# A change to a kernel

A Trainium2 kernel in raw Bass. Each change is traced through the code before it is run; then its result is given, and at the end why.

## The inputs

The reference program's inputs, by name, type and shape:

~~~text
x: float32 [6250, 128]
src: int32 [206250]
dst: int32 [206250]
edge_attr_128: float32 [206250, 128]
L0_gnn_w_self: float32 [128, 128]
L0_gnn_b_self: float32 [128]
L0_gnn_w_neigh: float32 [128, 128]
L0_gnn_b_neigh: float32 [128]
L1_gnn_u: float32 [64, 64]
L1_gnn_W1: float32 [256, 256]
L1_gnn_b1: float32 [256]
L1_gnn_W2: float32 [256, 256]
L1_gnn_b2: float32 [256]
L1_gnn_W3: float32 [448, 256]
L1_gnn_b3: float32 [256]
L1_gnn_W4: float32 [256, 128]
L1_gnn_b4: float32 [128]
L2_gnn_We: float32 [128, 128]
L2_gnn_be: float32 [128]
L2_gnn_W1: float32 [256, 128]
L2_gnn_b1: float32 [128]
L2_gnn_W2: float32 [128, 128]
L2_gnn_b2: float32 [128]
L3_gnn_W: float32 [128, 128]
L3_gnn_att_src: float32 [1, 4, 32]
L3_gnn_att_dst: float32 [1, 4, 32]
L3_gnn_bias: float32 [128]
L3_gnn_gamma: float32 [128]
L3_gnn_beta: float32 [128]
~~~

## The kernel

This version passes the check below. Parts that the changes do not touch are left out, as marked.

~~~python
from collections import namedtuple
from contextlib import ExitStack
import numpy as np
import concourse.bass as bass
from concourse import mybir
F32 = mybir.dt.float32
I32 = mybir.dt.int32
FR = mybir.dt.float32r
BF = mybir.dt.bfloat16
ALU = mybir.AluOpType
ACT = mybir.ActivationFunctionType
AX = mybir.AxisListType
P = 128
G = 4
BIG = 3.0e38
HROW = 132
HB = 136
S = 7
# ... lines 19 to 26 stand in the diff
    lo, hi = [], []
    for b in range(nb):
        ends = []
        for d, sign in ((b * P, -1), (min((b + 1) * P, n_nodes), 1)):
# ... lines 31 to 33 left out
        lo.append(max(0, int(ends[0] // P)))
        hi.append(min(nt, int(-(-ends[1] // P))))
    lo[0], hi[-1] = 0, nt
    first = [min(b for b in range(nb) if lo[b] <= t < hi[b]) for t in range(nt)]
    last = [max(b for b in range(nb) if lo[b] <= t < hi[b]) for t in range(nt)]
    return nb, nt, lo, hi, first, last
# ... lines 40 to 42 left out
def weave(n_places, opens, n_steps):
    at, line = [[] for _ in range(n_places)], []
    for i in range(n_places):
        line += [(b, k) for b in opens.get(i, []) for k in range(n_steps)]
        if line:
            at[i].append(line.pop(0))
    at[-1] += line
    return at
def tails(opens, offs, near, far):
    at, begun = {}, {}
    for p in sorted(opens):
        for b in opens[p]:
            begun[b] = max(p, begun.get(b - 1, -far) + near, begun.get(b - 2, -far) + far)
            for k, o in enumerate(offs):
                at.setdefault(begun[b] + o, []).append((b, k))
    return at
class Serial:
    def __init__(self, tick, own, idle):
        self.tick, self.own, self.idle = tick, own, idle
        self.at, self.gone, self.steps = 16, 0, 0
    def on(self, e):
        e.wait_ge(self.tick, self.at)
        self.at, self.steps = self.at + 16, self.steps + 1
# ... lines 66 to 70 left out
    def loop(self, nc, n, steps, gathers, body):
        at, gone, before = self.at, self.gone, self.steps
        with nc.Fori(0, n) as i:
            self.at, self.gone = i * (16 * steps) + at, i * (16 * gathers) + gone
            body(i)
        assert self.steps == before + steps
        self.at, self.gone, self.steps = at + 16 * n * steps, gone + 16 * n * gathers, before + n * steps
def build(nc, n_nodes, n_edges, n_rand, a, out):
    NB, NT, LO, HI, FIRST, LAST = plan(n_nodes, n_edges, n_rand)
    NS, B0, B1 = groups(NT, FIRST, LAST)
    NG = NT // G
    NTP = -(-NT // P)
# ... lines 83 to 86 left out
    ND = 5
    NU = 4
    CMID = S * NB // 2
    CB = 6
    NCB = -(-NB // CB)
    THIRD = -(-NB // 3)
# ... lines 93 to 98 stand in the diff
    SLO = [min(s for s in range(NS) if B0[s] <= b <= B1[s]) for b in range(NB)]
    SHI = [max(s for s in range(NS) if B0[s] <= b <= B1[s]) for b in range(NB)]
    LASTS = {}
    for b in range(NB):
        LASTS.setdefault(SHI[b], []).append(b)
    ctx = ExitStack()
    with ctx:
        def sb(name, shape, dt=F32, c=ctx):
            return c.enter_context(nc.sbuf_tensor(name, shape, dt))
        def sem(name):
            return ctx.enter_context(nc.semaphore(name))
# ... lines 110 to 118 left out
        atab = nc.dram_tensor("atab", [NS * P, NB * SL], BF)
        src = sb("src", [P, NT], I32)
        slot = sb("slot", [P, NS * GT])
        node = sb("node", [P, NS])
        xs = sb("xs", [P, NB, P])
# ... lines 124 to 126 left out
        iob = sb("iob", [P, P], BF)
        ioc = sb("ioc", [P, S * NB], BF)
        iota = sb("iota", [P, 256])
        npcol = sb("npcol", [P, NB])
        oh2 = sb("oh2", [P, ND, 256])
# ... lines 132 to 162 left out
        sd = sb("sd", [P, 2])
        small = sb("small", [P, 64])
        flag = sb("flag", [P, 8])
        flagi = sb("flagi", [1, 1], I32)
# ... lines 167 to 172 stand in the diff
        A, SUM = bank[0:2], bank[2:4]
        BT, BO = bank[6], bank[7]
        def heads(x):
            return x.rearrange("p (h c) -> p h c", h=4)
        def slots_of(s, i):
            return oh[:, s % 2, SL * i:SL * i + SL]
        def slots_all(s):
# ... lines 180 to 186 stand in the diff
        s_mid = sem("s_mid")
        s_tick, s_own, s_idle = sem("s_tick"), sem("s_own"), sem("s_idle")
        pre = ExitStack()
        w2 = sb("w2", [P, 2, 256], c=pre)
        w3c = sb("w3c", [64, 256], c=pre)
        u0 = sb("u0", [64, 1], c=pre)
        l2e = sb("l2e", [P, P], c=pre)
# ... lines 194 to 200 stand in the diff
        place = sb("place", [P, GT], c=pre)
        mid = sb("mid", [P, S * NB], c=pre)
# ... lines 203 to 212 stand in the diff
            (w2[:, :, :], a["L1_W2T"].rearrange("(c p) n -> p c n", p=P)),
            (w3[:, :, :], a["L1_W3"][0:384, :].rearrange("(c p) n -> p c n", p=P)),
            (w3c[:, :], a["L1_W3"][384:448, :]),
            (w4[:, :, :], a["L1_W4"].rearrange("(c p) n -> p c n", p=P)),
# ... lines 217 to 234 left out
        def prep_pool(e):
# ... lines 236 to 246 left out
            e.iota(mid[:, :], pattern=[[1, S * NB]], base=-CMID, channel_multiplier=0,
# ... lines 248 to 250 left out
            e.affine_select(out=mine[:, :], in_=mine[:, :], compare_op=ALU.is_ge, fill=0.0, base=0,
                            pattern=[[-S, GT]], channel_multiplier=1).then_inc(s_const, 1)
            e.wait_ge(s_const, 9)
            e.affine_select(out=mine[:, :], in_=mine[:, :], compare_op=ALU.is_ge, fill=0.0, base=S - 1,
                            pattern=[[S, GT]], channel_multiplier=-1).then_inc(s_const, 1)
            e.iota(place[:, :], pattern=[[-S, GT]], base=0, channel_multiplier=1,
# ... lines 257 to 261 left out
            s4 = sel[:, :, :].rearrange("q h (i j) -> q h i j", j=S)
            e.affine_select(out=s4, in_=s4, compare_op=ALU.not_equal, fill=1.0, base=0,
                            pattern=[[-1, 4], [-4, GT], [0, S]], channel_multiplier=1).then_inc(s_const, 1)
        def prep_sync(e):
            e.dma_start(d_cur, a["dstT"]).then_inc(s_idx, 16)
# ... lines 267 to 271 left out
            e.dma_start(xs[:, :, :], a["x_pad"].rearrange("(b p) f -> p b f", p=P)).then_inc(s_x, 16)
            e.dma_start(src[:, :], a["srcT"]).then_inc(s_src, 16)
            for o, i in WEIGHTS:
                i = i.rearrange("(o n) -> o n", o=1) if len(i.shape) == 1 else i
# ... lines 276 to 338 stand in the diff
            e.tensor_copy(flagi[:, :], bank[0][0:1, 0:1]).then_inc(s_prep_v, 1)
        def prep_tensor(e):
            e.wait_ge(s_const, 4)
            e.wait_ge(s_w, W_ALL)
# ... lines 343 to 348 left out
            e.matmul(bank[2][:, 0:128], l2e[:, :], l2w1[:, 1, :], start=True, stop=True).then_inc(s_prep_t, 1)
            e.matmul(bank[3][:, 0:128], cols[:, 2:3].broadcast_to([P, P]), l2w1[:, 1, :], start=True,
                     stop=True).then_inc(s_prep_t, 1)
            for m in range(2):
# ... lines 353 to 370 stand in the diff
            e.activation(b2w3[:, :], BO[0:1, 0:256], ACT.Copy).then_inc(s_prep_a, 1)
            e.wait_ge(s_prep_t, 4)
            e.activation(wew[:, :], bank[2][:, 0:128], ACT.Copy).then_inc(s_prep_a, 1)
            e.wait_ge(s_prep_t, 5)
            e.activation(bew[:, :], bank[3][:, 0:128], ACT.Copy).then_inc(s_prep_a, 1)
            e.wait_ge(s_prep_t, 7)
            e.activation(cols[:, 4:6], bank[4][:, 0:2], ACT.Copy).then_inc(s_prep_a, 1)
        with nc.Block() as block:
            block.gpsimd(prep_pool)
            block.sync(prep_sync)
            block.vector(prep_vector)
            block.tensor(prep_tensor)
            block.scalar(prep_scalar)
        pre.close()
        strays = nc.values_load(flagi[0:1, 0:1], min_val=0, max_val=5 * P)
        def expected():
            s_eat = [sem(f"s_eat{i}") for i in range(NEA)]
            d0 = Dense(*(sem(f"s_{n}0") for n in Dense._fields))
            s_oh1, s_node1, s_sum1, s_kept1, s_add1, s_oh3, s_node3, s_sum3, s_kept3, s_add3 = (
                sem(f"s_{n}{i}") for i in (1, 3) for n in ("oh", "node", "sum", "kept", "add"))
            s_ones0, s_mean0, s_turn0, s_turned0, s_lin0, s_norm0, s_root0, s_tx0, s_xT0, s_p0, s_pO0 = (
                sem(f"s_{n}0") for n in ("ones", "mean", "turn", "turned", "lin", "norm", "root", "tx", "xT", "p", "pO"))
            s_mean1, s_turn1, s_turned1, s_hid1, s_hidden1, s_lin1, s_norm1, s_root1, s_tx1, s_xT1, s_y1, s_yout1 = (
                sem(f"s_{n}1") for n in ("mean", "turn", "turned", "hid", "hidden", "lin", "norm", "root", "tx", "xT", "y",
                                         "yout"))
            s_store0 = [sem(f"s_store0_{i}") for i in range(2)]
            s_part2 = [sem(f"s_part2_{i}") for i in range(NAT)]
            s_split2, s_full2v, s_full2a, s_sum2, s_low2, s_kept2, s_node2, s_add2, s_clear2 = (
                sem(f"s_{n}2") for n in ("split", "full_v", "full_a", "sum", "low", "kept", "node", "add", "clear"))
            s_in2, s_turn2, s_hid2, s_lin2, s_norm2, s_root2, s_tx2, s_xT2, s_h2, s_hout2 = (
                sem(f"s_{n}2") for n in ("in", "turn", "hid", "lin", "norm", "root", "tx", "xT", "h", "hout"))
            v3, a3 = sem("s_post3_v"), sem("s_post3_a")
            s_ptab, s_htab, s_out = (sem(f"s_{n}") for n in ("ptab", "htab", "out"))
            s_mlp, s_edge, s_relu = (sem(f"s_{n}") for n in ("mlp", "edge", "relu"))
# ... lines 405 to 416 stand in the diff
            ohT = sb("ohT", [P, P], c=l3)
            away = sb("away", [P, P], c=l3)
            rT = sb("rT", [G * GT, P], c=l3)
# ... lines 420 to 431 left out
            l3.close()
            gathering.close()
            halves2 = ExitStack()
            yhl = sb("yhl", [P, NB, 256], FR, c=halves2)
            adj = sb("adj", [P, 3, THIRD * SL], FR, c=halves2)
            adjb = sb("adjb", [P, NAT, THIRD * SL], BF, c=halves2)
            over = sb("over", [P, 2, CB * P], c=halves2)
            halves2.close()
# ... lines 440 to 456 stand in the diff
                if layer == 1:
                    return s_row[i], 64 * (gi // NR1 + 1)
                before = len(range(i, NG, NR1)) if i < NR1 else 0
# ... lines 460 to 468 left out
            def slot_hots(e, s, s_oh, s_sum):
                if s >= 2:
                    e.wait_ge(s_sum, END[s - 2] + 1)
                e.tensor_tensor(slots_all(s), iota[:, 0:S].unsqueeze(1).broadcast_to([P, GT, S]),
                                slot[:, GT * s:GT * s + GT].unsqueeze(2).broadcast_to([P, GT, S]),
                                ALU.is_equal).then_inc(s_oh, 1)
            def node_hots(e, s, s_node, s_add, n, added):
                if s >= n:
                    e.wait_ge(s_add, added)
                e.tensor_scalar(oh2[0:SL, s % n, 0:wide(s)], iota[0:SL, 0:wide(s)], node[0:SL, s:s + 1], None,
                                ALU.is_equal).then_inc(s_node, 1)
            def keep(e, s, w, s_sum, s_add, s_kept, added):
                e.wait_ge(s_sum, END[s] + 1)
                if s >= ND:
                    e.wait_ge(s_add, added)
                e.activation(held[0:SL, s % ND, 0:w], SUM[s % 2][0:SL, 0:w], ACT.Copy).then_inc(s_kept, 1)
# ... lines 485 to 489 left out
            def add_nodes(e, b, w, c0, s_node, s_kept, per, s_read, reads, s_add):
                e.wait_ge(s_node, SHI[b] + 1)
                e.wait_ge(s_kept, per * (SHI[b] + 1))
                if b:
                    e.wait_ge(s_read, reads * b)
                for s in range(SLO[b], SHI[b] + 1):
                    c = (b - B0[s]) * P
                    m = e.matmul(acc1(b, w), oh2[0:SL, s % ND, c:c + P], held[0:SL, s % ND, c0:c0 + w], start=s == SLO[b],
                                 stop=s == SHI[b])
                m.then_inc(s_add, 1)
            def places(lag, offs, near, far):
# ... lines 501 to 506 left out
                at = tails({END[s] + lag + GT + 1: bs for s, bs in LASTS.items()}, offs, near, far)
                return max(at) + 1, hots, nodes, keeps, adds, at
            def codes(e, d, s):
                n = END[s] - GT * s + 1
                c = slice(GT * s, GT * s + n)
                if s:
                    e.wait_ge(d.code, 5 * s)
                e.tensor_scalar(gint[:, 0, 0:n], src[:, c], P - 1, None, ALU.bitwise_and).then_inc(d.code, 1)
                e.tensor_scalar(gint[:, 1, 0:n], src[:, c], 7, None, ALU.arith_shift_right).then_inc(d.code, 1)
                if s >= 2:
                    e.wait_ge(d.hot, 2 * (END[s - 2] + 1))
                e.wait_ge(d.code, 5 * s + 2)
                e.tensor_copy(low[:, s % 2, 0:n], gint[:, 0, 0:n]).then_inc(d.code, 1)
                e.scalar_tensor_tensor(out=code[:, s % 2, 0:n], in0=gint[:, 1, 0:n], scalar=float(S), in1=slot[:, c],
                                       op0=ALU.mult, op1=ALU.add).then_inc(d.code, 1)
                e.wait_ge(d.code, 5 * s + 4)
                e.tensor_scalar(code[:, s % 2, 0:n], code[:, s % 2, 0:n], -float(CMID), None, ALU.add).then_inc(d.code, 1)
            def dense_hots(e, d, q):
# ... lines 525 to 528 left out
                if q < NT:
                    s, i = q // GT, q % GT
                    if i == 0:
                        e.wait_ge(d.code, 5 * s + 5)
                    if q >= NU:
                        e.wait_ge(d.adj, q - NU + 1)
                    e.tensor_scalar(hotU[:, q % NU, :], iob[:, :], low[:, s % 2, i:i + 1], None, ALU.is_equal).then_inc(
                        d.hot, 1)
                    e.tensor_scalar(hotV[:, q % NU, 0:S * NB], ioc[:, :], code[:, s % 2, i:i + 1], None,
                                    ALU.is_equal).then_inc(d.hot, 1)
            def dense_blank(e, d, q):
                n = END[NS - 1] - GT * (NS - 1) + 1
                if q == NT and n < GT:
                    e.wait_ge(d.sum, NS - 2)
                    e.wait_ge(s_store0[(NS - 1) % 2], 16 * ((NS - 1) // 2))
                    e.memset(AT[(NS - 1) % 2][:, :, S * n:SL], 0.0).then_inc(d.blank, 1)
            def dense_counts(e, d, q):
                if 1 <= q <= NT:
                    t = q - 1
                    s, i = t // GT, t % GT
                    e.wait_ge(d.adj, t + 1)
                    if i == 0 and s >= 2:
                        e.wait_ge(d.sum, s - 1)
# ... lines 552 to 568 stand in the diff
                    if q >= 3:
# ... lines 570 to 576 stand in the diff
                        e.wait_ge(d.count, END[g] + 1)
# ... lines 578 to 586 stand in the diff
            N0, _, NODES0, KEEPS0, ADDS0, W0 = places(
                GT, (8, 14, 20, 26, 32, 33, 34, 35, 36, 42, 48, 54, 60, 62), GT, 64)
            def vector_post0(e, b, k):
                n, d, x, o = 5 * b, nd[:, b, :], xs[:, b, :], tail1(b)
                if k == 0:
                    e.wait_ge(d0.add, b + 1)
                    m = 6 * b
                    e.tensor_copy(d[:, 0:1], acc1(b, 129)[:, 128:129]).then_inc(s_mean0, 1)
                    e.wait_ge(s_mean0, m + 1)
                    e.tensor_scalar(d[:, 2:3], d[:, 0:1], 1.0, None, ALU.max).then_inc(s_mean0, 1)
                    e.tensor_scalar(d[:, 1:2], d[:, 0:1], 1.0, None, ALU.min).then_inc(s_mean0, 1)
                    e.tensor_scalar(d[:, 3:4], d[:, 0:1], 0.0, -BIG, ALU.is_equal, ALU.mult).then_inc(s_mean0, 1)
                    e.wait_ge(s_mean0, m + 2)
                    e.reciprocal(d[:, 2:3], d[:, 2:3]).then_inc(s_mean0, 1)
                    if b:
                        e.wait_ge(s_turn0, b)
                    e.wait_ge(s_mean0, m + 5)
                    e.tensor_scalar(mS[:, 0:128], acc1(b, 129)[:, 0:128], d[:, 2:3], None, ALU.mult).then_inc(s_mean0, 1)
# ... lines 605 to 615 left out
                elif k == 8:
                    e.wait_ge(s_norm0, n + 4)
                    e.tensor_scalar(x, r[:, :], mv[:, 0:1], sd[:, 1:2], ALU.subtract, ALU.mult).then_inc(s_norm0, 1)
            def scalar_post0(e, b, k):
                o = tail1(b)
                if k == 2:
# ... lines 622 to 624 left out
                    e.activation(tS[:, 0:2, :], o[:, 0:256].rearrange("p (c n) -> p c n", c=2), ACT.Copy).then_inc(
# ... lines 626 to 629 left out
                elif k == 10:
# ... lines 631 to 633 left out
                    e.activation(xT[:, 0, :], o[:, 0:128], ACT.Copy).then_inc(s_xT0, 1)
                elif k == 12:
# ... lines 636 to 638 left out
                    e.activation(pO[:, :], o[:, 0:256], ACT.Copy).then_inc(s_pO0, 1)
# ... lines 640 to 642 left out
            def tensor_post0(e, b, k):
                x, o = xs[:, b, :], tail1(b)
                if k == 1:
                    e.wait_ge(s_mean0, 6 * b + 6)
# ... lines 647 to 656 left out
                elif k == 9:
                    e.wait_ge(s_norm0, 5 * b + 5)
                    e.transpose(o[:, 0:128], x, ident[:, :]).then_inc(s_tx0, 1)
                elif k == 11:
# ... lines 661 to 683 stand in the diff
                        vector_post0(e, b, k)
            def scalar0(e):
# ... lines 686 to 701 stand in the diff
            N1, HOTS1, NODES1, KEEPS1, ADDS1, W1 = places(
                LAG1, (8, 14, 20, 26, 32, 38, 44, 45, 46, 47, 48, 54, 60, 66, 72), GT, 64)
            MLP = bank[1], bank[4], bank[5]
            def pool1(e):
                e.wait_ge(s_ptab, 16 * NB)
                for p in range(2):
                    e.wait_ge(s_store0[p], 16 * len(range(p, NS, 2)))
# ... lines 709 to 713 left out
            def sync1(e):
                e.wait_ge(s_ptab, 16 * NB)
                for p in range(2):
                    e.wait_ge(s_store0[p], 16 * len(range(p, NS, 2)))
# ... lines 718 to 726 left out
            def vector_post1(e, b, k):
                n, x = 5 * b, xs[:, b, :]
# ... lines 729 to 747 left out
                elif k == 10:
                    e.wait_ge(s_norm1, n + 4)
                    e.tensor_scalar(x, r[:, :], mv[:, 0:1], sd[:, 1:2], ALU.subtract, ALU.mult).then_inc(s_norm1, 1)
# ... lines 751 to 754 left out
            def scalar_post1(e, b, k):
                if k == 2:
# ... lines 757 to 759 left out
                    e.activation(tS[:, :, :], tail1(b)[:, 0:384].rearrange("p (c n) -> p c n", c=3), ACT.Copy).then_inc(
                        s_turned1, 1)
                    e.activation(indr[:, :], tail1(b)[0:1, 384:512], ACT.Copy).then_inc(s_turned1, 1)
# ... lines 763 to 772 left out
                elif k == 12:
# ... lines 774 to 776 left out
                    e.activation(xT[:, :, :], tail1(b)[:, 0:256].rearrange("p (c n) -> p c n", c=2), ACT.Copy).then_inc(
                        s_xT1, 1)
            def tensor_post1(e, b, k):
                o = tail1(b)
                if k == 1:
# ... lines 782 to 784 left out
                    e.transpose(o[:, 0:128], xs[:, b, :], ident[:, :])
# ... lines 786 to 788 left out
                elif k == 3:
                    e.wait_ge(s_turned1, 2 * b + 2)
                    for m in range(2):
                        om, c = o[:, m * P:(m + 1) * P], slice(m * P, (m + 1) * P)
# ... lines 793 to 802 left out
                elif k == 11:
                    e.wait_ge(s_norm1, 5 * b + 5)
                    e.wait_ge(s_mean1, 2 * b + 2)
                    e.transpose(o[:, 0:128], xs[:, b, :], ident[:, :])
# ... lines 807 to 809 left out
                    e.matmul(o[:, 0:128], xT[:, 0, :], l2w1[:, 0, :], start=True, stop=False)
                    e.matmul(o[:, 0:128], xT[:, 1, :], wew[:, :], start=False, stop=True).then_inc(s_y1, 1)
            def group1(gi, h=None):
# ... lines 813 to 818 stand in the diff
                    if (q - 3) % 2 == 0 and 0 <= gi < NG:
                        if m % 2 == 0:
                            e.wait_ge(*row_sem(1, gi))
                        e.wait_ge(s_mlp, m + 1)
# ... lines 823 to 826 left out
                    if q in NODES1:
                        node_hots(e, NODES1[q], s_node1, s_add1, ND, B1[max(0, NODES1[q] - ND)] + 1)
                    for b, k in W1.get(q, []):
                        vector_post1(e, b, k)
            def scalar1(e):
                for q in range(N1):
# ... lines 833 to 836 left out
                    if q in KEEPS1:
                        keep(e, KEEPS1[q], 384, s_sum1, s_add1, s_kept1, B1[max(0, KEEPS1[q] - ND)] + 1)
                    for b, k in W1.get(q, []):
                        scalar_post1(e, b, k)
            def tensor1(e):
                e.wait_ge(s_pO0, NB)
                for q in range(N1):
# ... lines 844 to 855 left out
                    if 0 <= t < NT:
# ... lines 857 to 864 left out
                        e.matmul(SUM[s % 2][0:SL, 0:384], slots_of(s, i), rv1[:, t // G % NR1, t % G, :], start=i == 0,
                                 stop=t == END[s]).then_inc(s_sum1, 1)
                    for b in LASTS.get(ADDS1.get(q), []):
                        add_nodes(e, b, 384, 0, s_node1, s_kept1, 1, s_mean1, 2, s_add1)
# ... lines 869 to 874 left out
            def full2(u):
                v = by_vector(u)
                return s_full2v if v else s_full2a, sum(by_vector(w) == v for w in range(u + 1))
# ... lines 878 to 880 left out
            def pool2(e):
                e.wait_ge(s_sum2, 3 * NS)
                e.memset(oh[:, :, :], 0.0).then_inc(s_clear2, 1)
            def sync2(e):
                e.wait_ge(s_sum1, NT)
                e.wait_ge(s_mlp, 2 * NG)
                for u in range(3 * NS):
# ... lines 888 to 890 left out
                    e.dma_start(adjb[:, u % NAT, 0:n], atab[u // 3 * P:(u // 3 + 1) * P, c:c + n]).then_inc(
                        s_part2[u % NAT], 16)
            def part_ready(e, u):
# ... lines 894 to 897 left out
                return adj[:, u % 3, 0:n], adjb[:, u % NAT, 0:n]
            def split2(e, c):
                b = slice(CB * c, min(CB * c + CB, NB))
                y, hi, lo = hs[:, b, 0:128], yhl[:, b, 0:128], yhl[:, b, 128:256]
# ... lines 902 to 905 left out
                e.scalar_tensor_tensor(out=u, in0=y, scalar=SPLIT, in1=y, op0=ALU.mult, op1=ALU.subtract).then_inc(s_split2, 1)
                e.wait_ge(s_split2, 3 * c + 1)
                e.scalar_tensor_tensor(out=hi, in0=y, scalar=SPLIT, in1=u, op0=ALU.mult, op1=ALU.subtract).then_inc(s_split2, 1)
                e.wait_ge(s_split2, 3 * c + 2)
                e.tensor_tensor(lo, y, hi.bitcast(F32), ALU.subtract).then_inc(s_split2, 1)
            def vector_post2(e, b, k):
                n, x, o = 5 * b, xs[:, b, :], tail1(b)
# ... lines 913 to 928 left out
                elif k == 8:
                    e.wait_ge(s_norm2, n + 4)
                    e.tensor_scalar(x, r[:, :], mv[:, 0:1], sd[:, 1:2], ALU.subtract, ALU.mult).then_inc(s_norm2, 1)
            def scalar_post2(e, b, k):
# ... lines 933 to 941 left out
                elif k == 10:
# ... lines 943 to 945 left out
                    e.activation(xT[:, 0, :], o[:, 0:128], ACT.Copy).then_inc(s_xT2, 1)
                elif k == 12:
                    e.wait_ge(s_h2, b + 1)
                    e.activation(hs[:, b, :], o[:, 0:HB], ACT.Copy).then_inc(s_hout2, 1)
# ... lines 950 to 952 left out
            def tensor_post2(e, b, k):
# ... lines 954 to 963 left out
                elif k == 9:
                    e.wait_ge(s_norm2, 5 * b + 5)
                    e.transpose(o[:, 0:128], xs[:, b, :], ident[:, :]).then_inc(s_tx2, 1)
# ... lines 967 to 969 left out
            def vector2(e):
                e.wait_ge(s_sum1, NT)
                for q in range(N2):
                    if q < NCB:
# ... lines 974 to 977 left out
                    if q - 1 in KEEPS2:
# ... lines 979 to 981 left out
                        e.tensor_tensor(h[:, 128:256], SUM[s % 2][0:SL, 0:128], h[:, 0:128], ALU.add).then_inc(s_kept2, 1)
# ... lines 983 to 986 left out
            def scalar2(e):
                e.wait_ge(s_sum1, NT)
                for q in range(N2):
                    for u in FULL2.get(q, []):
                        if not by_vector(u):
                            e.activation(*part_ready(e, u), ACT.Copy).then_inc(s_full2a, 1)
                    if q in KEEPS2:
                        s = KEEPS2[q]
                        e.wait_ge(s_sum2, 3 * s + 3)
                        if s >= ND:
                            e.wait_ge(s_add2, B1[s - ND] + 1)
                        e.activation(held[0:SL, s % ND, 0:128], SUM[s % 2][0:SL, 128:256], ACT.Copy).then_inc(s_low2, 1)
                    for b, k in W2.get(q, []):
                        scalar_post2(e, b, k)
            def tensor2(e):
                e.wait_ge(s_yout1, NB)
                for q in range(N2):
                    g, i = q // GT, q % GT
                    for h in range(NB * i // GT, NB * (i + 1) // GT) if g < NS else ():
# ... lines 1006 to 1010 left out
                        if g == 0 and h % CB == 0:
                            e.wait_ge(s_split2, 3 * (h // CB) + 3)
# ... lines 1013 to 1024 left out
            s_hots, s_pack, s_ohT, s_turn, s_rT, s_spread, s_o2, s_o2T, s_dst, s_top, s_most, s_logit_in, s_logit, s_exp, \
                s_weigh = (sem(f"s_{n}") for n in ("hots", "pack", "ohT", "turn", "rT", "spread", "o2", "o2T", "dst", "top",
# ... lines 1027 to 1032 left out
            def pool3(e):
# ... lines 1034 to 1040 left out
            def sync3(e):
# ... lines 1042 to 1046 left out
            def front3(e, s, k):
# ... lines 1048 to 1065 left out
                elif k == 6:
                    e.wait_ge(s_top, n + 2)
                    e.tensor_reduce(top[0:SL, :], tops[0:SL, :, :], AX.X, ALU.max).then_inc(s_top, 1)
# ... lines 1069 to 1103 left out
                elif k == 14:
# ... lines 1105 to 1107 left out
                    e.tensor_tensor(zl[:, 0:m, :], zl[:, 0:m, :], z[:, 0:m, 4:8], ALU.subtract).then_inc(s_logit, 1)
            def vector_post3(e, b, k):
# ... lines 1110 to 1122 left out
                elif k == 2:
                    e.wait_ge(v3, n + 5)
                    e.tensor_reduce(most, m3[:, :, :].rearrange("p k h -> p h k"), AX.X, ALU.max).then_inc(v3, 1)
                elif k == 3:
                    e.wait_ge(v3, n + 6)
                    e.tensor_tensor(m3[:, :, :], m3[:, :, :], most.unsqueeze(1).broadcast_to([P, 3, 4]), ALU.subtract).then_inc(v3, 1)
# ... lines 1129 to 1163 left out
                elif k == 16:
# ... lines 1165 to 1167 left out
                    e.tensor_scalar(r[:, :], m, mv[:, 0:1], sd[:, 1:2], ALU.subtract, ALU.mult).then_inc(v3, 1)
# ... lines 1169 to 1174 left out
                elif k == 19:
                    e.wait_ge(v3, n + 26)
                    e.scalar_tensor_tensor(out=m, in0=r[:, :], scalar=0.0, in1=xs[:, b, :], op0=ALU.max,
# ... lines 1178 to 1182 left out
                elif k == 23:
# ... lines 1184 to 1186 left out
                    e.tensor_scalar(mS[:, 128:256], m, mv[:, 0:1], sd[:, 1:2], ALU.subtract, ALU.mult).then_inc(v3, 1)
# ... lines 1188 to 1211 left out
            def scalar3(e):
                for u in range(NS + 8):
                    f, c = u - 1, u - 3
                    for k in range(GT):
                        if 0 <= c < NS and k == 0:
# ... lines 1217 to 1219 left out
                            for i in range(2):
                                e.activation(x2[0:SL, c % 4, i, 0:HROW], SUM[c % 2][0:SL, 0:HROW], ACT.Copy, bias=0.0,
                                             scale=par[0:SL, i:i + 1]).then_inc(s_kept3, 1)
                        if 0 <= f < NS and k == 1:
# ... lines 1224 to 1227 left out
                            e.activation(pk[:, 0:tiles(f), :], rows3(f, tiles(f))[:, :, 128:132], ACT.Copy).then_inc(s_pack, 1)
                        if 0 <= f < NS and k == 3:
# ... lines 1230 to 1233 left out
                            e.activation(ohT[0:SL, :], bank[4][0:SL, 0:P], ACT.Copy).then_inc(s_ohT, 1)
                            if f:
                                e.wait_ge(s_spread, f)
                            e.activation(rT[0:4 * tiles(f), :], bank[4][0:4 * tiles(f), P:2 * P], ACT.Copy).then_inc(s_rT, 1)
                        if 0 <= f < NS and k == 5:
# ... lines 1239 to 1242 left out
                            e.activation(o2T[:, 0:nb, :], bank[6][:, 0:nb * SL].rearrange("p (b q) -> p b q", b=nb),
                                         ACT.Copy).then_inc(s_o2T, 1)
# ... lines 1245 to 1250 left out
            def tensor3(e):
                e.wait_ge(s_hout2, NB)
                for u in range(NS + 4):
                    f, g, c = u - 1, u - 2, u - 3
                    for k in range(GT):
# ... lines 1256 to 1304 left out
                        if 0 <= g < NS and t <= END[g]:
                            e.wait_ge(s_weigh, -(-GT // CH) * g + k // CH + 1)
                            if k == 0 and g >= 2:
                                e.wait_ge(s_kept3, 2 * (g - 1))
# ... lines 1309 to 1316 stand in the diff
        def any_order():
            V, S, T, GP, D = nc.vector, nc.scalar, nc.tensor, nc.gpsimd, nc.sync
            D.wait_ge(s_x, 16)
# ... lines 1320 to 1322 left out
            row, acc = ring[:, 0:257], ring[:, 512:769]
            iob, ohg, oTg, away = (ring[:, 1024 + i * P:1024 + (i + 1) * P] for i in range(4))
            v4, mg, df, pcb = ring[:, 1536:2048], ring[:, 2048:2052], ring[:, 2052:2053], ring[:, 2053:2054]
            z4, l4 = ring[:, 2056:2060], ring[:, 2060:2064]
            dbi = ring[:, 2064:2192].bitcast(I32)
            eat = ring[:, 2192:2320]
            x, h, d, am_ = xs[:, 0, :], hs[:, 0, :], nd[:, 0, :], am[:, :]
# ... lines 1330 to 1336 left out
            def copy(o, i):
                on(S).activation(o, i, ACT.Copy).then_inc(s_tick, 16)
# ... lines 1339 to 1351 left out
            def norm(o, i):
                on(V).bn_stats(out=st[:, :], in_=i).then_inc(s_tick, 16)
                on(V).bn_aggr(out=mv[:, :], in_=st[:, :]).then_inc(s_tick, 16)
                on(S).activation(sd[:, 0:1], mv[:, 1:2], ACT.Sqrt, bias=epsc[:, 0:1]).then_inc(s_tick, 16)
                on(V).reciprocal(sd[:, 1:2], sd[:, 0:1]).then_inc(s_tick, 16)
                ts(o, i, mv[:, 0:1], sd[:, 1:2], ALU.subtract, ALU.mult)
# ... lines 1358 to 1385 left out
            def end1(b):
# ... lines 1387 to 1393 left out
                for m in range(2):
                    o, c = BO[:, m * P:(m + 1) * P], slice(m * P, (m + 1) * P)
# ... lines 1396 to 1399 left out
                for m in range(2):
                    on(S).activation(hT[:, m, :], BO[:, m * P:(m + 1) * P], ACT.Relu, bias=cols[:, 4 + m:5 + m],
# ... lines 1402 to 1412 left out
            def end2(b):
                tt(r[:, :], acc[:, 0:128], h[:, 0:128], ALU.add)
                tr(BT[:, 0:128], r[:, :])
                on(S).activation(xT[:, 0, :], BT[:, 0:128], ACT.Relu, bias=cols[:, 3:4], scale=1.0).then_inc(s_tick, 16)
# ... lines 1417 to 1425 left out
            def end3(b):
                tt(z, h[:, 128:132], h[:, 132:136], ALU.add)
                stt(z, z, 0.2, z, ALU.mult, ALU.max)
                tt(z, z, am_[:, 4:8], ALU.subtract)
                on(S).activation(w, z, ACT.Exp, bias=0.0, scale=1.0).then_inc(s_tick, 16)
# ... lines 1431 to 1476 left out
            def tile3_max(g, j):
# ... lines 1478 to 1483 left out
                on(V).tensor_reduce(z4, v, AX.X, ALU.max).then_inc(s_tick, 16)
                tt(mg, mg, z4, ALU.max)
            def tile3_sum(g, j):
# ... lines 1487 to 1493 left out
                on(S).activation(row[:, 128:132], l4, ACT.Exp, bias=0.0, scale=1.0).then_inc(s_tick, 16)
# ... lines 1495 to 1502 left out
            def blocks(n_tiles, steps, body):
                on(V).tensor_copy(iob, iota[:, 0:128]).then_inc(s_tick, 16)
                ts(pcb, npcol[:, 0:1], -1.0, None, ALU.mult)
                def block(b):
# ... lines 1507 to 1555 left out
            D.wait_ge(s_tick, one.at)
# ... lines 1557 to 1560 left out
def lay_out(inputs, n_nodes, n_edges, n_rand):
    nb, nt, lo, hi, first, last = plan(n_nodes, n_edges, n_rand)
# ... lines 1563 to 1619 left out
~~~

## The check

Each version is built for the chip and then run in the instruction-level simulator with its race detector on. The run must end, and the outputs must be finite and agree with the reference within bounds. A version can fail by a data race, a semaphore race, a deadlock, NaN or inf, wrong values, a read of memory that it has not written, or a refusal by the build. The simulator fills memory that was never written with NaN and refuses most reads of bytes that still belong to an earlier tile.

## Change 1, to the kernel above

~~~diff
--- before.py
+++ after.py
@@ -19,8 +19,8 @@
 GT = P // S
 SL = S * GT
 X2W = HROW + 5
-YW = 386
-Dense = namedtuple("Dense", "code hot adj count low blank sum kept node add")
+YW = 258
+Dense = namedtuple("Dense", "code hot adj count low blank sum kept node add clear")
 def plan(n_nodes, n_edges, n_rand):
     nb = -(-n_nodes // P)
     nt = -(-n_edges // (P * G)) * G
@@ -93,6 +93,7 @@
     PARTS = [min(THIRD, NB - THIRD * k) for k in range(3)]
     NAT = 4
     SPLIT = 4097.0
+    PIECE = next(n for n in range(2048, 0, -1) if NB * SL % n == 0)
     assert max(LAST[t] - FIRST[t] for t in range(NT)) <= 1 and max(B1[s] - B0[s] for s in range(NS)) <= 1
     assert (NRING * G) % GT == 0
     END = [min(GT * s + GT, NT) - 1 for s in range(NS)]
@@ -167,6 +168,10 @@
         gidx = sb("gidx", [P, 2], I32)
         held = sb("held", [P, ND, 384])
         gathering = ExitStack()
+        halves0 = ExitStack()
+        xhl = sb("xhl", [P, NB, YW], FR, c=halves0)
+        at0 = sb("at0", [P, 2, NB * SL], FR, c=halves0)
+        halves0.close()
         ring = sb("ring", [P, NRING * G * HROW], c=gathering)
         oh = sb("oh", [P, 2, GT * (SL + S)], c=gathering)
         bank = [ctx.enter_context(nc.psum_tensor(f"bank{i}", [P, 512], F32)) for i in range(8)]
@@ -180,7 +185,7 @@
             return oh[:, s % 2, :].rearrange("p (i c) -> p i c", c=SL + S)[:, :, 0:S]
         s_const = sem("s_const")
         s_src, s_idx, s_w, s_x = (sem(f"s_{n}") for n in ("src", "idx", "w", "x"))
-        s_xhi, s_xrest, s_xmid, s_xlo = (sem(f"s_x{n}") for n in ("hi", "rest", "mid", "lo"))
+        s_xhi, s_xlo = (sem(f"s_x{n}") for n in ("hi", "lo"))
         s_prep_v, s_prep_t, s_prep_a = (sem(f"s_prep_{n}") for n in "vta")
         s_row = [sem(f"s_row{i}") for i in range(NRING)]
         s_ea = [sem(f"s_ea{i}") for i in range(NR1)]
@@ -194,7 +199,7 @@
         attb = sb("attb", [P, 2, P], c=pre)
         ends = sb("ends", [P, 4, NTP], I32, c=pre)
         span = sb("span", [P, 4, NTP], c=pre)
-        rest = sb("rest", [P, 2, CB * P], c=pre)
+        over0 = sb("over0", [P, 2, CB * P], c=pre)
         tmp = sb("tmp", [P, NT], c=pre)
         sbase = sb("sbase", [P, NS], I32, c=pre)
         dslot = sb("dslot", [P, NS], I32, c=pre)
@@ -203,10 +208,8 @@
         odd = sb("odd", [P, GT], c=pre)
         hflat = hs[:, :, :].rearrange("p a b -> p (a b)")
         d_cur, d_nxt, d_head = (hflat[:, i * NT:(i + 1) * NT].bitcast(I32) for i in range(3))
-        ysp = ring[:, :].bitcast(BF)[:, 0:NB * YW].rearrange("p (b f) -> p b f", f=YW)
         def x_part(c):
-            b = slice(CB * c, min(CB * c + CB, NB))
-            return b, rest[:, c % 2, 0:(b.stop - b.start) * P].rearrange("p (b f) -> p b f", f=P)
+            return slice(CB * c, min(CB * c + CB, NB))
         WEIGHTS = [
             (wA[:, 0, :], a["L0_selfT"]), (wA[:, 1, :], a["L0_neighT"]),
             (w1x[:, :], a["L1_W1"][0:128, :]), (w1e[:, :], a["L1_W1"][128:256, :]),
@@ -276,63 +279,66 @@
                 e.dma_start(o, i).then_inc(s_w, 16)
         def prep_vector(e):
             e.memset(slot[:, :], -1.0).then_inc(s_prep_v, 1)
-            e.memset(oh[:, :, :], 0.0).then_inc(s_prep_v, 1)
             e.wait_ge(s_idx, 96)
-            e.wait_ge(s_prep_v, 2)
+            e.wait_ge(s_prep_v, 1)
             e.tensor_tensor(slot[:, 0:NT], d_cur, d_head, ALU.subtract).then_inc(s_prep_v, 1)
             e.tensor_tensor(span[:, 0, :], ends[:, 0, :], ends[:, 2, :], ALU.subtract).then_inc(s_prep_v, 1)
             e.tensor_tensor(span[:, 3, :], ends[:, 1, :], ends[:, 2, :], ALU.subtract).then_inc(s_prep_v, 1)
             e.tensor_tensor(span[:, 2, :], ends[:, 1, :], ends[:, 0, :], ALU.subtract).then_inc(s_prep_v, 1)
-            e.wait_ge(s_prep_v, 5)
+            e.wait_ge(s_prep_v, 4)
             e.tensor_tensor(span[:, 1, :], span[:, 3, :], ends[:, 3, :], ALU.subtract).then_inc(s_prep_v, 1)
-            e.wait_ge(s_prep_v, 7)
+            e.wait_ge(s_prep_v, 6)
             e.tensor_reduce(flag[:, 0:1], span[:, 0, :], AX.X, ALU.min).then_inc(s_prep_v, 1)
             e.tensor_reduce(flag[:, 1:2], span[:, 1, :], AX.X, ALU.max).then_inc(s_prep_v, 1)
             e.tensor_reduce(flag[:, 4:5], span[:, 2, :], AX.X, ALU.max).then_inc(s_prep_v, 1)
             e.tensor_tensor(tmp[:, :], d_nxt, d_cur, ALU.subtract).then_inc(s_prep_v, 1)
+            e.wait_ge(s_prep_v, 10)
+            e.tensor_reduce(flag[:, 2:3], tmp[:, :], AX.X, ALU.min).then_inc(s_prep_v, 1)
             e.wait_ge(s_prep_v, 11)
-            e.tensor_reduce(flag[:, 2:3], tmp[:, :], AX.X, ALU.min).then_inc(s_prep_v, 1)
+            e.tensor_tensor(tmp[:, 0:NT - 1], d_cur[:, 1:NT], d_cur[:, 0:NT - 1], ALU.subtract).then_inc(s_prep_v, 1)
             e.wait_ge(s_prep_v, 12)
-            e.tensor_tensor(tmp[:, 0:NT - 1], d_cur[:, 1:NT], d_cur[:, 0:NT - 1], ALU.subtract).then_inc(s_prep_v, 1)
+            e.tensor_reduce(flag[:, 3:4], tmp[:, 0:NT - 1], AX.X, ALU.min).then_inc(s_prep_v, 1)
             e.wait_ge(s_prep_v, 13)
-            e.tensor_reduce(flag[:, 3:4], tmp[:, 0:NT - 1], AX.X, ALU.min).then_inc(s_prep_v, 1)
-            e.wait_ge(s_prep_v, 14)
             e.tensor_scalar(flag[:, 0:1], flag[:, 0:1], 0.0, None, ALU.is_lt).then_inc(s_prep_v, 1)
             e.tensor_scalar(flag[:, 1:2], flag[:, 1:2], 0.0, None, ALU.is_ge).then_inc(s_prep_v, 1)
             e.tensor_scalar(flag[:, 2:3], flag[:, 2:3], 0.0, None, ALU.is_lt).then_inc(s_prep_v, 1)
             e.tensor_scalar(flag[:, 3:4], flag[:, 3:4], 0.0, None, ALU.is_le).then_inc(s_prep_v, 1)
             e.tensor_scalar(flag[:, 4:5], flag[:, 4:5], float(S), None, ALU.is_ge).then_inc(s_prep_v, 1)
-            e.wait_ge(s_prep_v, 19)
+            e.wait_ge(s_prep_v, 18)
             e.tensor_reduce(flag[:, 5:6], flag[:, 0:5], AX.X, ALU.add).then_inc(s_prep_v, 1)
             e.wait_ge(s_const, 12)
             e.tensor_tensor(place[:, :], place[:, :], mine[:, :], ALU.mult).then_inc(s_prep_v, 1)
             e.tensor_tensor(odd[:, :], odd[:, :], mine[:, :], ALU.mult).then_inc(s_prep_v, 1)
-            e.wait_ge(s_prep_v, 22)
+            e.wait_ge(s_prep_v, 21)
             e.tensor_reduce(small[:, 0:1], place[:, :], AX.X, ALU.add).then_inc(s_prep_v, 1)
             e.tensor_reduce(par[:, 0:1], odd[:, :], AX.X, ALU.add).then_inc(s_prep_v, 1)
             e.tensor_tensor(node[0:SL, :], dslot[0:SL, :], sbase[0:SL, :], ALU.subtract).then_inc(s_prep_v, 1)
-            e.wait_ge(s_prep_v, 25)
+            e.wait_ge(s_prep_v, 24)
             e.tensor_scalar(node[0:SL, :], node[0:SL, :], small[0:SL, 0:1], None, ALU.add).then_inc(s_prep_v, 1)
             e.tensor_scalar(par[:, 1:2], par[:, 0:1], -1.0, 1.0, ALU.mult, ALU.add).then_inc(s_prep_v, 1)
             e.wait_ge(s_mid, 1)
             e.tensor_copy(ioc[:, :], mid[:, :]).then_inc(s_mid, 1)
             e.tensor_copy(iob[:, :], iota[:, 0:P]).then_inc(s_mid, 1)
+            e.wait_ge(s_x, 16)
             for c in range(NCB + 1):
                 if c < NCB:
-                    b, u = x_part(c)
-                    e.wait_ge(s_xhi, c + 1)
+                    b = x_part(c)
+                    u = over0[:, c % 2, 0:(b.stop - b.start) * P].rearrange("p (b f) -> p b f", f=P)
                     if c >= 2:
-                        e.wait_ge(s_xlo, c - 1)
-                    e.tensor_tensor(u, xs[:, b, :], ysp[:, b, 0:128], ALU.subtract).then_inc(s_xrest, 1)
+                        e.wait_ge(s_xhi, 2 * c - 2)
+                    e.scalar_tensor_tensor(out=u, in0=xs[:, b, :], scalar=SPLIT, in1=xs[:, b, :], op0=ALU.mult,
+                                           op1=ALU.subtract).then_inc(s_xhi, 1)
                 if c:
-                    b, u = x_part(c - 1)
-                    e.wait_ge(s_xmid, c)
-                    e.tensor_tensor(ysp[:, b, 256:384], u, ysp[:, b, 128:256], ALU.subtract).then_inc(s_xlo, 1)
+                    b = x_part(c - 1)
+                    u = over0[:, (c - 1) % 2, 0:(b.stop - b.start) * P].rearrange("p (b f) -> p b f", f=P)
+                    e.wait_ge(s_xhi, 2 * c - 1)
+                    e.scalar_tensor_tensor(out=xhl[:, b, 0:128], in0=xs[:, b, :], scalar=SPLIT, in1=u, op0=ALU.mult,
+                                           op1=ALU.subtract).then_inc(s_xhi, 1)
             e.wait_ge(s_w, W_ALL)
             for s in range(2):
                 e.tensor_tensor(attb[:, s, :], attb[:, s, :], w3l[:, 0:128], ALU.mult).then_inc(s_prep_v, 1)
             for s in range(2):
-                e.wait_ge(s_prep_v, 28 + s)
+                e.wait_ge(s_prep_v, 27 + s)
                 e.tensor_reduce(w3l[:, 128 + 4 * s:132 + 4 * s], heads(attb[:, s, :]), AX.X, ALU.add).then_inc(
                     s_prep_v, 1)
             e.wait_ge(s_prep_t, 8)
@@ -353,18 +359,9 @@
                 e.matmul(bank[4][:, m:m + 1], w3c[:, m * P:(m + 1) * P], u0[:, :], start=True, stop=False)
                 e.matmul(bank[4][:, m:m + 1], rows[0:1, 768 + m * P:768 + (m + 1) * P], ones[0:1, 0:1], start=False,
                          stop=True).then_inc(s_prep_t, 1)
-            e.wait_ge(s_prep_v, 20)
+            e.wait_ge(s_prep_v, 19)
             e.matmul(bank[0][0:1, 0:1], flag[:, 5:6], onec[:, :], start=True, stop=True).then_inc(s_prep_t, 1)
         def prep_scalar(e):
-            e.wait_ge(s_x, 16)
-            for c in range(NCB + 1):
-                if c < NCB:
-                    b, u = x_part(c)
-                    e.activation(ysp[:, b, 0:128], xs[:, b, :], ACT.Copy).then_inc(s_xhi, 1)
-                if c:
-                    b, u = x_part(c - 1)
-                    e.wait_ge(s_xrest, c)
-                    e.activation(ysp[:, b, 128:256], u, ACT.Copy).then_inc(s_xmid, 1)
             e.wait_ge(s_prep_t, 2)
             e.activation(w23[:, :, :], BT[:, :].rearrange("p (c n) -> p c n", c=2), ACT.Copy).then_inc(s_prep_a, 1)
             e.wait_ge(s_prep_t, 3)
@@ -405,12 +402,10 @@
             l1 = ExitStack()
             ea = sb("ea", [P, NEA, G, P], c=l1)
             l1.close()
-            l2 = ExitStack()
-            at1 = sb("at1", [P, NB * SL], BF, c=l2)
-            gint = sb("gint", [P, 2, GT], I32, c=l2)
-            low = sb("low", [P, 2, GT], c=l2)
-            code = sb("code", [P, 2, GT], c=l2)
-            l2.close()
+            o = NU * (P + 352) // 2
+            gint, low, code = (hflat[:, o + 2 * GT * i:o + 2 * GT * (i + 1)].rearrange("p (u c) -> p u c", u=2)
+                               for i in range(3))
+            gint = gint.bitcast(I32)
             l3 = ExitStack()
             hots = sb("hots", [P, GT, S], c=l3)
             pk = sb("pk", [P, GT, 4], c=l3)
@@ -440,17 +435,11 @@
             def view(n, w):
                 return ring[:, 0:n * G * w].rearrange("p (n g f) -> p n g f", n=n, g=G)
             rv1 = view(NR1, 384)
-            halves = ring[:, :].bitcast(BF)
-            at = [0]
-            def columns(n):
-                at[0] = -(-at[0] // 32) * 32 + n
-                return halves[:, at[0] - n:at[0]]
-            at[0] = NB * YW
-            at0 = columns(NB * SL)
-            hotU = columns(NU * P).rearrange("p (n c) -> p n c", n=NU)
-            hotV = columns(NU * 352).rearrange("p (n c) -> p n c", n=NU)
+            hbf = hflat.bitcast(BF)
+            hotU = hbf[:, 0:NU * P].rearrange("p (n c) -> p n c", n=NU)
+            hotV = hbf[:, NU * P:NU * (P + 352)].rearrange("p (n c) -> p n c", n=NU)
             ADJ = bank[1], bank[4], bank[5]
-            AT = tuple(t.rearrange("p (b c) -> p b c", c=SL) for t in (at0, at1[:, :]))
+            AT = tuple(at0[:, i, :].rearrange("p (b c) -> p b c", c=SL) for i in range(2))
             rv3 = ring[:, :].rearrange("p (t f) -> p t f", f=HROW)
             def row_sem(layer, gi):
                 i = gi % (NR1 if layer == 1 else NRING)
@@ -552,17 +541,15 @@
                         e.wait_ge(s_store0[s % 2], 16 * (s // 2))
                     e.activation(AT[s % 2][:, :, S * i:S * i + S],
                                  ADJ[t % 3][:, 0:S * NB].rearrange("p (b j) -> p b j", j=S), ACT.Copy).then_inc(d.count, 1)
-            def thirds_kept(e, d, s, w):
+            def halves_kept(e, d, s):
                 e.wait_ge(d.sum, s + 1)
                 if s >= ND:
                     e.wait_ge(d.add, B1[s - ND] + 1)
-                e.activation(held[0:SL, s % ND, 0:w - 128], SUM[s % 2][0:SL, 128:w], ACT.Copy).then_inc(d.low, 1)
-            def thirds_added(e, d, s):
-                h = held[0:SL, s % ND, :]
+                e.activation(held[0:SL, s % ND, 128:YW], SUM[s % 2][0:SL, 128:YW], ACT.Copy).then_inc(d.low, 1)
+            def halves_added(e, d, s):
+                h = held[0:SL, s % ND, 128:256]
                 e.wait_ge(d.low, s + 1)
-                e.tensor_tensor(h[:, 128:256], h[:, 0:128], h[:, 128:256], ALU.add).then_inc(d.kept, 1)
-                e.wait_ge(d.kept, 2 * s + 1)
-                e.tensor_tensor(h[:, 128:256], SUM[s % 2][0:SL, 0:128], h[:, 128:256], ALU.add).then_inc(d.kept, 1)
+                e.tensor_tensor(h, SUM[s % 2][0:SL, 0:128], h, ALU.add).then_inc(d.kept, 1)
             def dense_adjacency(e, d, q):
                 if q < NT:
                     e.wait_ge(d.hot, 2 * q + 2)
@@ -570,7 +557,7 @@
                         e.wait_ge(d.count, q - 2)
                     e.matmul(ADJ[q % 3][:, 0:S * NB], hotU[:, q % NU, :], hotV[:, q % NU, 0:S * NB], start=True,
                              stop=True).then_inc(d.adj, 1)
-            def dense_sums(e, d, q, w):
+            def dense_sums(e, d, q):
                 g, i = q // GT - 1, q % GT
                 if 0 <= g < NS:
                     if i == 0:
@@ -578,9 +565,11 @@
                         if g == NS - 1 and END[g] - GT * g + 1 < GT:
                             e.wait_ge(d.blank, 1)
                         if g >= 2:
-                            e.wait_ge(d.kept, 2 * (g - 1))
+                            e.wait_ge(d.kept, g - 1)
                     for h in range(NB * i // GT, NB * (i + 1) // GT):
-                        m = e.matmul(SUM[g % 2][0:SL, 0:w], AT[g % 2][:, h, :], ysp[:, h, 0:w], start=h == 0,
+                        if g == 0 and h % CB == 0:
+                            e.wait_ge(s_xlo, h // CB + 1)
+                        m = e.matmul(SUM[g % 2][0:SL, 0:YW], AT[g % 2][:, h, :], xhl[:, h, :], start=h == 0,
                                      stop=h == NB - 1)
                     if i == GT - 1:
                         m.then_inc(d.sum, 1)
@@ -661,23 +650,32 @@
                     e.wait_ge(s_xT0, b + 1)
                     e.matmul(o[:, 0:256], xT[:, 0, :], w1x[:, :], start=True, stop=False)
                     e.matmul(o[:, 0:256], ones[:, :], rows[:, 256:512], start=False, stop=True).then_inc(s_p0, 1)
-            def sync0(e):
+            def pool0(e):
+                for c in range(NCB):
+                    b = x_part(c)
+                    e.tensor_tensor(xhl[:, b, 128:256], xs[:, b, :], xhl[:, b, 0:128].bitcast(F32), ALU.subtract).then_inc(
+                        s_xlo, 1)
                 for s in range(NS):
                     e.wait_ge(d0.count, END[s] + 1)
                     if s == NS - 1 and END[s] - GT * s + 1 < GT:
                         e.wait_ge(d0.blank, 1)
-                    e.dma_start(atab[s * P:(s + 1) * P, :], AT[s % 2].rearrange("p b c -> p (b c)")).then_inc(
+                    e.dma_start(atab[s * P:(s + 1) * P, :].rearrange("p (k c) -> p k c", c=PIECE),
+                                at0[:, s % 2, :].bitcast(F32).rearrange("p (k c) -> p k c", c=PIECE)).then_inc(
                         s_store0[s % 2], 16)
+                e.wait_ge(d0.sum, NS)
+                for p in range(2):
+                    e.wait_ge(s_store0[p], 16 * len(range(p, NS, 2)))
+                e.memset(oh[:, :, :], 0.0).then_inc(d0.clear, 1)
             def vector0(e):
                 e.wait_ge(s_src, 16)
                 e.wait_ge(s_mid, 3)
-                e.wait_ge(s_prep_v, 32)
-                e.memset(ysp[:, :, 384:386], 1.0).then_inc(s_ones0, 1)
+                e.wait_ge(s_prep_v, 31)
+                e.memset(xhl[:, :, 256:YW].bitcast(F32), 1.0).then_inc(s_ones0, 1)
                 for q in range(N0):
                     dense_hots(e, d0, q)
                     dense_blank(e, d0, q)
                     if q - 1 in KEEPS0:
-                        thirds_added(e, d0, KEEPS0[q - 1])
+                        halves_added(e, d0, KEEPS0[q - 1])
                     if q in NODES0:
                         node_hots(e, NODES0[q], d0.node, d0.add, ND, B1[max(0, NODES0[q] - ND)] + 1)
                     for b, k in W0.get(q, []):
@@ -686,16 +684,16 @@
                 for q in range(N0):
                     dense_counts(e, d0, q)
                     if q in KEEPS0:
-                        thirds_kept(e, d0, KEEPS0[q], 385)
+                        halves_kept(e, d0, KEEPS0[q])
                     for b, k in W0.get(q, []):
                         scalar_post0(e, b, k)
             def tensor0(e):
                 e.wait_ge(s_ones0, 1)
                 for q in range(N0):
                     dense_adjacency(e, d0, q)
-                    dense_sums(e, d0, q, 385)
+                    dense_sums(e, d0, q)
                     for b in LASTS.get(ADDS0.get(q), []):
-                        add_nodes(e, b, 129, 128, d0.node, d0.kept, 2, s_mean0, 6, d0.add)
+                        add_nodes(e, b, 129, 128, d0.node, d0.kept, 1, s_mean0, 6, d0.add)
                     for b, k in W0.get(q, []):
                         tensor_post0(e, b, k)
             LAG1 = 3 * G
@@ -813,6 +811,7 @@
                 return rv1[:, gi % NR1, :, 0:256] if h is None else rv1[:, gi % NR1, 2 * h:2 * h + 2, 0:256]
             def vector1(e):
                 e.wait_ge(s_ptab, 16 * NB)
+                e.wait_ge(d0.clear, 1)
                 for q in range(N1):
                     m = (q - 3) // 2
                     gi = m // 2
@@ -1309,8 +1308,8 @@
                             e.matmul(SUM[g % 2][0:SL, 0:HROW], slots_of(g, k), rv3[:, t % (NRING * G), :], start=k == 0,
                                      stop=t == END[g]).then_inc(s_sum3, 1)
             with nc.Block() as block:
-                block.gpsimd(lambda e: [f(e) for f in (pool1, pool2, pool3)])
-                block.sync(lambda e: [f(e) for f in (sync0, sync1, sync2, sync3)])
+                block.gpsimd(lambda e: [f(e) for f in (pool0, pool1, pool2, pool3)])
+                block.sync(lambda e: [f(e) for f in (sync1, sync2, sync3)])
                 block.vector(lambda e: [f(e) for f in (vector0, vector1, vector2, vector3)])
                 block.scalar(lambda e: [f(e) for f in (scalar0, scalar1, scalar2, scalar3)])
                 block.tensor(lambda e: [f(e) for f in (tensor0, tensor1, tensor2, tensor3)])
~~~

### Trace

1. Hunks in order.
 - YW goes 386→258; Dense gains `clear`; PIECE is new.
 - `xhl` [P,NB,258] and `at0` [P,2,NB*SL], both FR, are allocated and released before `ring` and `oh`, so they share their bytes.
 - s_xrest and s_xmid go; `rest` becomes `over0`; `ysp` goes.
 - prep_vector loses the `oh` memset, is renumbered, and gets a two-operation split per chunk.
 - prep_tensor waits for 19; prep_scalar loses its split.
 - gint, low, code, hotU and hotV move into `hflat`.
 - AT becomes two FR slots; thirds become halves; dense_sums uses `xhl` and s_xlo.
 - sync0 becomes pool0, which computes the low half, stores `atab` and clears `oh`.
 - vector0 waits for 31; vector1 waits for d0.clear; `per` becomes 1.

2. s_prep_v count. The slot memset gives 1, slot 2, span0 3, span3 4, span2 5. `wait_ge(s_prep_v, 4)` covers span3. span1 is 6, flags 7 to 9, tmp 10. Wait 10, flag2 is 11, wait 11 before tmp is rewritten (12), flag3 13. Five compares end at 18 and flag5 is 19, which is what prep_tensor waits for. place and odd are 20 and 21; small, par and node 22 to 24; then 25 and 26. attb is 27 and 28, matched by `27 + s`; the reductions are 29 and 30; flagi is 31. All printed waits agree. Any s_prep_v wait in the left-out lines cannot be checked.

3. The new split, over0 slot c%2. Every over0 access is on the Vector queue, and so is every s_xhi increment.
 - c=0: `u0` into slot 0, count 1.
 - c=1: `u1` into slot 1, count 2. Then `wait_ge(s_xhi, 2 * c - 1)` = 1, so u0 is complete; hi0 reads slot 0 and brings the count to 3.
 - c=2: `wait_ge(s_xhi, 2 * c - 2)` = 2. Then u2 writes slot 0.

4. Does a count of 2 cover hi0, the last reader of slot 0? The increments are u0=1, u1=2, hi0=3, u2=4, hi1=5, u3=6, hi2=7. So u_c is 2c for c≥1 and hi_k is 2k+3 for k<NCB-1. The reader to be retired is hi_{c-2}, number 2c-1. The wait asks for 2c-2, which is only u_{c-1}.
 At c=3 it asks for 4 (u2) while hi1, reading slot 1, is 5. For the last chunk, c=NCB-1, it is again one short. The gap recurs every trip from c=2 to NCB-1.

5. Does anything else order hi0 before u2? No wait stands between hi0 and u2 except the one for 2. No other engine takes part. The replaced loop waited `s_xlo, c - 1`, exactly the increment of the Vector operation that last read the slot. The file guards the same kind of reuse elsewhere: tmp's rewrite waits for flag2's increment, and `low` waits on d.hot, which Vector itself increments. The Trainium skill on the Vector engine says the drain is a start-to-start gap and no data-visibility fence for read-after-write. It states no completion guarantee for this overwrite that a detector working by semaphores could use. The read of over0 slot 0 by hi0 and its write by u2 are therefore unordered by any semaphore.

6. Read-after-write in that loop: hi_{c-1} waits for 2c-1, while u_{c-1} is 2c-2 (1 for c=1). Covered. With NCB chunks, hi_{NCB-1} waits for 2·NCB-1 against 2·NCB-2, also covered. The values match split2's formula, so hi and the remainder are sound.

7. pool0 reads `xhl[:, b, 0:128]` after the Block boundary. Its result goes to columns 128:256 with s_xlo. Tensor waits `h // CB + 1` in g==0 before reading chunk h//CB: h=0 asks 1, h=6 asks 2. vector_post0 rewrites xs only after d0.add, which needs whole sums and hence every s_xlo. Closed.

8. Columns: hi 0:128, lo 128:256, ones 256:258. Scalar copies SUM 128:258 into held 128:258; Vector adds SUM 0:128 into held 128:256. add_nodes reads from 128, width 129, so 128:257, and the count is at acc column 128. kept now rises once per slot group: g=2 waits 1 (group 0), and add_nodes' per is 1. These agree. 258 columns fit one bank.

9. `hflat`: hotU and hotV use 4·480=1920 BF elements, or 960 words; o=960. gint, low and code take 36 words each, ending at 1068, within NB·136 words for the likely NB near 50. d_cur, d_nxt and d_head are used only in prep, before the barrier. hs is rewritten by layer outputs only after later Tensor work. No overlap in time is visible.

10. Stores: at0 is read through an F32 bitcast and atab is BF, so the DMA casts. The Trainium skill allows a casting DMA only from GpSimd, and pool0 is on that queue. PIECE divides NB*SL, so both sides split alike. Scalar reuses an AT slot after s_store0 and d.sum. dense_blank's memset now has an FR output where the ones memset bitcasts to F32; whether the builder minds is not shown, and the Trainium skill does not say.

11. `oh` clear: pool0 waits d0.sum NS and both store counts before the memset, so all at0 and xhl readers are finished. vector1 waits d0.clear before slot_hots. pool1 and sync1 write ring only after ptab and the stores. NRING is left out, so whether xhl+at0 fit within ring+oh cannot be totalled; xhl lies first, and at0 is used only after `pre` closes.

12. No cycle appears: pool0's low halves need nothing from the main block, and its stores wait on Scalar counts, which wait on Tensor and, from the third group on, on the store two groups back.

13. Weighing. The one finding traced to numbers is the wait one increment short on over0, met in the prep block before anything else runs. Its doubt is whether the detector demands a semaphore for a Vector overwrite behind a Vector read; the file's habits suggest it does. The FR memset and the hidden sizes rank below it. The forecast is a data race on `over0` at c=2.

Verdict before the run: it fails with a data race (chance of passing: 36 in 100).

### Result

The version was refused by the build.

~~~text
AssertionError: memset: ap has dtype dt.float32r, which MEMSET cannot write (the compiler back end fails NEFF generation with NCC_IXCG864, an ISA check); memset a float32 bitcast of the access pattern instead, ap.bitcast(dt.float32), which fills it with the constant's float32 bits (a float32r matmul truncates the low 12 mantissa bits of whatever the tile holds)
  line 1313, in expected: block.vector(lambda e: [f(e) for f in (vector0, vector1, vector2, vector3)])
  line 1313, in <lambda>: block.vector(lambda e: [f(e) for f in (vector0, vector1, vector2, vector3)])
  line 676, in vector0: dense_blank(e, d0, q)
  line 533, in dense_blank: e.memset(AT[(NS - 1) % 2][:, :, S * n:SL], 0.0).then_inc(d.blank, 1)
~~~

## Trying a fix

Step 10 named this memset and left it open. The refusal at line 533, `dense_blank`, settles it: `AT` is now a view of the float32r `at0`, and MEMSET cannot write that dtype. The repair is the float32 bitcast the message asks for; the ones memset on `xhl` already has it.

~~~diff
--- before.py
+++ after.py
@@ -531,5 +531,5 @@
                     e.wait_ge(d.sum, NS - 2)
                     e.wait_ge(s_store0[(NS - 1) % 2], 16 * ((NS - 1) // 2))
-                    e.memset(AT[(NS - 1) % 2][:, :, S * n:SL], 0.0).then_inc(d.blank, 1)
+                    e.memset(AT[(NS - 1) % 2][:, :, S * n:SL].bitcast(F32), 0.0).then_inc(d.blank, 1)
             def dense_counts(e, d, q):
                 if 1 <= q <= NT:
~~~

The bitcast keeps shape, bytes and count, and zero has the same bits in both dtypes, so the refusal goes and no wait moves. What it may have hidden remains: the `over0` wait of `2 * c - 2`, one short of the last reader, though reader and writer share the in-order Vector queue, and the left-out size `NRING`. These leave a moderate doubt. Chance of passing: 62 in 100.

The patched version failed with a data race.

~~~text
RaceCondition: Single-core race (core 0)
WRITE(over0) without proper synchronization with prior op READ(over0) which is DVE instruction #31, but this WRITE is only synchronized with DVE instructions through #30.
Prior Instruction I-159 : DVE TensorScalarPtr wait:S[s_xhi]>=1 out=[dt.float32r@xhl_set:[[12642, 128], [258, 6], [1, 128]]] in=[dt.float32@xs_set:[[6272, 128], [1, 768]], 4097, dt.float32@over0_set:[[1536, 128], [1, 768]]] op0=AluOpType.mult reverse0=False op1=AluOpType.subtract reverse1=False apply_transpose=False is_tensor_scalar_addr=False is_scalar_tensor_tensor=True is_tensor_tensor_scan=False negate_second_output=False  update:S[s_xhi]++1
[cut]
~~~

### A second try, on top of the first

The first fault is gone: the build accepts the bitcast memset, and the race in `prep_vector` that the refusal hid now shows. The unsynchronised operation is a WRITE of `over0`; the prior one, I-159, is DVE instruction #31, which reads `over0` and waits for `s_xhi` 1. The message is cut before the writer. Vector increments `s_xhi` in the order u0=1, u1=2, hi0=3, u2=4, so I-159 is hi0 and #30 is u1. At c=2, `2 * c - 2` asks for 2 and leaves hi0 uncounted, as steps 4 and 5 found. For every c from 2, hi of chunk c-2 makes 2c-1, so the wait has to ask for that. The other `s_xhi` wait, before hi, already covers its u.

~~~diff
--- before.py
+++ after.py
@@ -326,5 +326,5 @@
                     u = over0[:, c % 2, 0:(b.stop - b.start) * P].rearrange("p (b f) -> p b f", f=P)
                     if c >= 2:
-                        e.wait_ge(s_xhi, 2 * c - 2)
+                        e.wait_ge(s_xhi, 2 * c - 1)
                     e.scalar_tensor_tensor(out=u, in0=xs[:, b, :], scalar=SPLIT, in1=xs[:, b, :], op0=ALU.mult,
                                            op1=ALU.subtract).then_inc(s_xhi, 1)
~~~

Before u of chunk c, Vector has issued c earlier u operations and c-1 hi operations, exactly 2c-1 increments. The new count is therefore reachable and includes the last reader of the slot, so no deadlock arises. The main block was not reached in a checked run: the overlap of `xhl` and `at0` with `ring` and `oh`, the casting stores and left-out lines may still hold a fault, though the traced waits agree. Chance of passing: 76 in 100.

The patched version passed the check.

The run confirms that the two patched lines remove the refusal and the race together; the patched version was not run on a chip. The patch cures both faults for the check and keeps the whole change. The count of `2 * c - 1` is the exact increment of the slot's last reader. It gives up any overlap of that reader with the next u. For c from 2 to NCB-1 the wait before hi then adds nothing, while on the last trip, which issues no u, it is still needed; a third `over0` slot would be another place to mend.

## Why change 1 failed

MEMSET may not have a float32r output. The rule comes from the message, and it applies to the short last group, the one case in which `dense_blank` emits its call. Before the change the same line was legal, because `AT` was built from `halves = ring[:, :].bitcast(BF)` and from `at1`, declared `BF`.

The second rule is that a slot may be rewritten once a wait counts the increment of its last reader, also where reader and writer share the Vector queue. The detector asks for this in the `over0` loop, where no explicit drain stands between reader and writer. Before the change `e.wait_ge(s_xlo, c - 1)` counted exactly that reader, since `s_xlo` rose once per chunk. The change lets two operations per chunk raise `s_xhi`, and its count stopped one short.

On a chip. The build refuses this version, so no program exists and nothing reaches a chip.

The trace in hindsight. Step 10 saw that the ones memset bitcasts and that this one does not, then left the point open, and step 13 ranked it below the race. The hint was printed: `xhl[:, :, 256:YW].bitcast(F32)` is a bitcast for a constant fill, with no other purpose there.

Step 13 also placed the `over0` race first because it is "met in the prep block before anything else runs". A refusal while the instructions are emitted comes before any run, so it hides every race.

Steps 3 to 5 hold. The first try's run reported the race that they counted, which settles the doubt of step 13 whether the detector demands a semaphore there. The forecast had a real fault, but not the first one to show.

To carry over. When a change retypes a buffer to float32r, list every instruction that writes it, edge-case fills included, and check that each memset goes through a float32 bitcast. An odd bitcast on a sibling line in the same change is a reason to check the lines without one. When two operations share one semaphore, number their increments and see that some wait before each slot's rewrite counts at least the number of its last reader, on the same engine too.
